# A change to a kernel

A Trainium2 kernel in Tile for eight cores. Each change is traced through the code before it is run; then its result is given, and at the end why.

## The inputs

From the reference program:

~~~python
kernel_name = 'mk_cond_seq_d1_seqx_r4_8a4a62'
~~~

The reference program's inputs, by name, type and shape, before any split over the cores:

~~~text
x: bfloat16 [16, 256, 256]
cond_1024: bfloat16 [16, 256]
L0_cond_adaln_mamba_w: bfloat16 [256, 768]
L0_cond_adaln_mamba_b: bfloat16 [768]
L0_cond_adaln_mlp_w: bfloat16 [256, 768]
L0_cond_adaln_mlp_b: bfloat16 [768]
L0_cond_mlp_w1: bfloat16 [256, 512]
L0_cond_mlp_w2: bfloat16 [256, 512]
L0_cond_mlp_w3: bfloat16 [512, 256]
L0_cond_fwd_in_w: bfloat16 [256, 1024]
L0_cond_fwd_xproj_w: bfloat16 [512, 640]
L0_cond_fwd_dt_bias: bfloat16 [512]
L0_cond_fwd_A_log: bfloat16 [512, 64]
L0_cond_fwd_D: bfloat16 [512]
L0_cond_fwd_out_w: bfloat16 [512, 256]
L0_cond_bwd_in_w: bfloat16 [256, 1024]
L0_cond_bwd_xproj_w: bfloat16 [512, 640]
L0_cond_bwd_dt_bias: bfloat16 [512]
L0_cond_bwd_A_log: bfloat16 [512, 64]
L0_cond_bwd_D: bfloat16 [512]
L0_cond_bwd_out_w: bfloat16 [512, 256]
~~~

## The kernel

This version passes the check below.

~~~python
from concourse import mybir
BF = mybir.dt.bfloat16
F32 = mybir.dt.float32
ALU = mybir.AluOpType
ACTF = mybir.ActivationFunctionType
ENG = mybir.EngineType
EPS = 1e-5
PRE = "L0_cond_"
DIRS = ("fwd", "bwd")
T = 512
L = 256
TC = 8
def input_shard_spec():
    ax = ("core_a", "core_b", "hbm")
    return {"x": (ax, None, None), "cond_1024": (ax, None)}
def kernel(tc, ins, outs):
    nc = tc.nc
    W = {k[len(PRE):]: v[:] for k, v in ins.items() if k.startswith(PRE)}
    x, cond, out = ins["x"][:], ins["cond_1024"][:], outs[0][:]
    with tc.sbuf_pool(name="const", bufs=1) as cp:
        IJ = cp.tile([128, 3, 128], BF, name="IJ")
        M32 = cp.tile([128, 32], BF, name="M32")
        M64 = cp.tile([128, 64], BF, name="M64")
        ones = cp.tile([1, 128], BF, name="ones")
        nc.gpsimd.memset(IJ[:], 0.0)
        def diag(ap, n, base, step):
            nc.gpsimd.affine_select(out=ap, in_=ap, pattern=[[step, n]], compare_op=ALU.not_equal, fill=1.0, base=base, channel_multiplier=1)
        diag(IJ[:, 0, :], 128, 0, -1)
        diag(IJ[:, 1, 0:64], 64, -63, 1)
        diag(IJ[:, 1, 64:128], 64, -127, 1)
        diag(IJ[:, 2, 64:128], 64, 0, -1)
        diag(IJ[:, 2, 0:64], 64, -64, -1)
        nc.gpsimd.memset(M32[:], 0.0)
        for l in range(4):
            diag(M32[:], 32, -32 * l, -1)
        nc.gpsimd.memset(M64[:], 0.0)
        for l in range(2):
            diag(M64[:], 64, -64 * l, -1)
        nc.gpsimd.memset(ones[:], 1.0)
        mhalf = cp.tile([128, 4], F32, name="mhalf")
        nc.gpsimd.memset(mhalf[:], -0.5)
        xt = cp.tile([128, 4, 256], BF, name="xt")
        ow, dD = {}, {}
        xs, sz, dtX, Ut, Ax, dcb, yg, ysb, CT, bc = {}, {}, {}, {}, {}, {}, {}, {}, {}, {}
        for d in DIRS:
            xs[d] = cp.tile([128, 4, T], BF, name=f"xs_{d}")
            sz[d] = cp.tile([128, 4, T], BF, name=f"sz_{d}")
            dtX[d] = cp.tile([128, 8, L], BF, name=f"dtX_{d}")
            Ut[d] = cp.tile([128, 4, 512], BF, name=f"Ut_{d}")
            Ax[d] = cp.tile([128, 2, 8, 64], BF, name=f"Ax_{d}")
            dcb[d] = cp.tile([128, 4, 64], BF, name=f"dcb_{d}")
            CT[d] = cp.tile([128, L], BF, name=f"CT_{d}")
            bc[d] = cp.tile([128, 4, 128], BF, name=f"bc_{d}")
            ysb[d] = cp.tile([128, 4, 512], BF, name=f"ysb_{d}")
            dD[d] = cp.tile([128, 4, 128], BF, name=f"dD_{d}")
            ow[d] = cp.tile([128, 4, 256], BF, name=f"ow_{d}")
        g1 = cp.tile([128, 256], F32, name="g1")
        g2 = cp.tile([128, 256], F32, name="g2")
        m2 = cp.tile([128, 4, 2], F32, name="m2")
        def layernorm(pool, src, name):
            st = pool.tile([128, 4, 6], F32, name=f"st_{name}")
            mv = pool.tile([128, 4, 2], F32, name=f"mv_{name}")
            rs = pool.tile([128, 4], F32, name=f"rs_{name}")
            xn = pool.tile([128, 4, 256], BF, name=f"xn_{name}")
            for k in range(4):
                nc.vector.bn_stats(out=st[:, k, :], in_=src[:, k, :])
                nc.vector.bn_aggr(out=mv[:, k, :], in_=st[:, k, :])
            nc.vector.tensor_scalar(out=rs[:], in0=mv[:, :, 1], scalar1=EPS, scalar2=None, op0=ALU.add)
            nc.gpsimd.tensor_tensor(out=rs[:], in0=rs[:], in1=mhalf[:], op=ALU.pow)
            for k in range(4):
                nc.vector.tensor_scalar(out=xn[:, k, :], in0=src[:, k, :], scalar1=mv[:, k, 0:1], scalar2=rs[:, k:k + 1], op0=ALU.subtract, op1=ALU.mult)
            return xn
        CH = [1, 2, 2, 2, 4, 4, 4, 4] + [TC] * 29
        CT0 = [1 + sum(CH[:c]) for c in range(len(CH))]
        CHUNK = [0] + [c for c, n in enumerate(CH) for _ in range(n)]
        GN = [min(8, 16 // n) for n in CH]
        NB = [32 // g for g in GN]
        END = [sum(NB[:c + 1]) for c in range(len(CH))]
        ORDER = [(c, f, g0, r) for c, n in enumerate(CH) for f in range(2) for g0 in range(0, 8, GN[c]) for r in range(2)]
        Bx, E, A, Y, H, TMP, Cx = {}, {}, {}, {}, {}, {}, {}
        with (
            tc.sbuf_pool(name="early", bufs=1) as ep,
            tc.psum_pool(name="psA", bufs=2) as psA,
            tc.manual_schedule(engines={ENG.PE, ENG.DVE, ENG.Activation, ENG.Pool}),
        ):
            emitted = 0
            def make_B(d, tb, h, lo, hi, eng):
                if lo == 0:
                    Bx[d, tb, h] = ep.tile([128, 32, 64], BF, name=f"Bx_{d}", bufs=2)
                n = hi - lo
                eng.tensor_tensor(out=Bx[d, tb, h][:, lo:hi], in0=bc[d][:, tb, 0:64].unsqueeze(1).to_broadcast([128, n, 64]), in1=M64[:, 32 * h + lo:32 * h + hi].unsqueeze(2).to_broadcast([128, n, 64]), op=ALU.mult)
            def put_C(d, tb, h):
                view = Cx[d, h][:].rearrange("p (t s) -> p t s", s=65)[:, :, 32 * h]
                t0 = tb * 64 + h * 32
                nc.gpsimd.tensor_copy(out=view, in_=CT[d][:, t0:t0 + 32])
            def make_E(d, c, eng):
                e = E[d, c] = ep.tile([128, 8, TC, 32], BF, name=f"E_{d}", bufs=2)
                n, t0 = CH[c], CT0[c]
                eng.tensor_tensor(out=e[:, :, 0:n], in0=dtX[d][:, :, t0:t0 + n].unsqueeze(3).to_broadcast([128, 8, n, 32]), in1=M32[:].unsqueeze(1).unsqueeze(1).to_broadcast([128, 8, n, 32]), op=ALU.mult)
            def bank():
                nonlocal emitted
                if emitted >= len(ORDER):
                    return
                c, f, g0, r = ORDER[emitted]
                emitted += 1
                d, n = DIRS[f], CH[c]
                G = GN[c]
                if g0 == 0 and r == 0:
                    A[d, c] = ep.tile([128, TC, 512], BF, name=f"A_{d}", bufs=3)
                ag = psA.tile([128, 512], F32, name="arg")
                R = slice(r * 64, r * 64 + 64)
                for g in range(G):
                    for b in range(2):
                        nc.tensor.matmul(ag[b * 64:b * 64 + 64, g * 32 * n:(g + 1) * 32 * n], lhsT=Ax[d][R, b, g0 + g, :], rhs=E[d, c][R, g0 + g, 0:n].rearrange("p t e -> p (t e)"), start=True, stop=True)
                o = A[d, c][:, 0:n].rearrange("p t (g r e) -> p g t r e", g=8, r=2)[:, g0:g0 + G, :, r, :]
                nc.scalar.activation(out=o, in_=ag[:, 0:G * n * 32].rearrange("p (g t e) -> p g t e", g=G, t=n), func=ACTF.Exp, scale=-1.0)
                if g0 + G == 8 and r == 1 and c + 2 < len(CH):
                    make_E(d, c + 2, nc.gpsimd)
            adw, inx, inz, xpw, alog, dtb, Dk, adT, adr, hT, dtbf = {}, {}, {}, {}, {}, {}, {}, {}, {}, {}, {}
            for s in ("mamba", "mlp"):
                adw[s] = ep.tile([128, 2, 768], BF, name=f"adw_{s}")
                adT[s] = ep.tile([128, 4], BF, name=f"adT_{s}")
                adr[s] = ep.tile([1, 256], BF, name=f"adr_{s}")
            for d in DIRS:
                inz[d] = ep.tile([128, 2, 512], BF, name=f"inz_{d}")
                xpw[d] = ep.tile([128, 4, 640], BF, name=f"xpw_{d}")
                hT[d] = ep.tile([128, 2, 4, 2, 64], BF, name=f"hT_{d}")
                Dk[d] = ep.tile([128, 4], BF, name=f"Dk_{d}")
            cT = ep.tile([128, 2, 2], BF, name="cT")
            cB = ep.tile([128, 2, 2, 64], BF, name="cB")
            S = ep.tile([128, 2, 2, 128], BF, name="S")
            u, dt = sz, ysb
            def modvec(ps, s, m):
                for c in range(4):
                    o = ps[:, 2 * c:2 * c + 2]
                    for k in range(2):
                        nc.tensor.matmul(o, lhsT=adw[s][:, k, c * 128:(c + 1) * 128], rhs=cT[:, k, :], start=(k == 0), stop=(k == 1))
                pv = ps[:, 0:8].rearrange("p (c b) -> p c b", c=4)
                nc.vector.tensor_tensor(out=m[:], in0=pv, in1=adT[s][:].unsqueeze(2).to_broadcast([128, 4, 2]), op=ALU.add)
                nc.vector.tensor_scalar(out=m[:, 2:4, :], in0=m[:, 2:4, :], scalar1=1.0, scalar2=None, op0=ALU.add)
            def gate(s, g):
                ps = psA.tile([128, 512], F32, name="arg")
                for k in range(2):
                    nc.tensor.matmul(ps[:, :256], lhsT=cB[:, k].rearrange("p b i -> p (b i)"), rhs=adw[s][:, k, 512:768], start=(k == 0), stop=False)
                nc.tensor.matmul(ps[:, :256], lhsT=ones[:], rhs=adr[s][:], start=False, stop=True)
                nc.scalar.activation(out=g[:], in_=ps[:, :256], func=ACTF.Copy)
            def zproj(d, m):
                ps = psA.tile([128, 512], F32, name="arg")
                for k in range(2):
                    nc.tensor.matmul(ps[:], lhsT=inz[d][:, k, m * 128:(m + 1) * 128], rhs=hT[d][:, k].rearrange("p a b t -> p (a b t)"), start=(k == 0), stop=(k == 1))
                nc.scalar.activation(out=sz[d][:, m, :], in_=ps[:], func=ACTF.Copy)
            def permute_rest(d, dg):
                ps = psA.tile([128, 512], F32, name="arg")
                tok = dt[d][:, dg, :].rearrange("p (k b i) -> p k b i", k=4, b=2)
                for jj in range(2):
                    for b in range(2):
                        nc.tensor.matmul(ps[:, jj * 192:(jj + 1) * 192], lhsT=S[:, jj, b, :], rhs=tok[:, 1:4, 1 - b, :], start=(b == 0), stop=(b == 1))
                nc.scalar.activation(out=dtX[d][:, 2 * dg:2 * dg + 2, 64:256], in_=ps[:, 0:384].rearrange("p (g t) -> p g t", g=2), func=ACTF.Copy)
            def c_state(ps, d, lo, hi):
                n = (hi - lo) * 64
                for b in range(2):
                    for k in range(4):
                        nc.tensor.matmul(ps[b * 64:(b + 1) * 64, 0:n], lhsT=xpw[d][:, k, 576:640], rhs=xs[d][:, k, :].rearrange("p (k b i) -> p k b i", k=4, b=2)[:, lo:hi, 1 - b, :], start=(k == 0), stop=(k == 3))
                return CT[d][:, lo * 64:hi * 64], ps[:, 0:n]
            def c_rest(d):
                o, i_ = c_state(psA.tile([128, 512], F32, name="arg"), d, 1, 4)
                nc.scalar.activation(out=o, in_=i_, func=ACTF.Copy)
            def u_tok(ps, d, tb):
                for m in range(4):
                    nc.tensor.matmul(ps[:, m * 128:(m + 1) * 128], lhsT=u[d][:, m, tb * 128:(tb + 1) * 128], rhs=IJ[:, 0, :], start=True, stop=True)
            def u_rest(d, tb):
                ps = psA.tile([128, 512], F32, name="arg")
                u_tok(ps, d, tb)
                nc.scalar.activation(out=Ut[d][:, tb, :], in_=ps[:], func=ACTF.Copy)
            with (
                tc.sbuf_pool(name="pre", bufs=1) as pp,
                tc.psum_pool(name="psP", bufs=6) as ps0,
            ):
                def misc():
                    return ps0.tile([128, 512], F32, name="misc")
                def load(eng, dst, src):
                    eng.dma_start(out=dst, in_=src)
                def kp(w):
                    return w.rearrange("(k p) n -> p k n", p=128)
                c2 = pp.tile([2, 256], BF, name="c2")
                for d in DIRS:
                    inx[d] = pp.tile([128, 2, 512], BF, name=f"inx_{d}")
                    alog[d] = pp.tile([128, 4, 64], BF, name=f"alog_{d}")
                    dtb[d] = pp.tile([128, 4], BF, name=f"dtb_{d}")
                load(nc.scalar, c2[:], cond)
                load(nc.sync, xt[0:64], x[1].rearrange("(k p) d -> p k d", p=64))
                load(nc.scalar, xt[64:128], x[0].rearrange("(k p) d -> p k d", p=64))
                load(nc.sync, adw["mamba"][:], kp(W["adaln_mamba_w"]))
                load(nc.scalar, adT["mamba"][:], W["adaln_mamba_b"][0:512].rearrange("(k p) -> p k", p=128))
                for d in DIRS:
                    load(nc.sync, alog[d][:], kp(W[f"{d}_A_log"]))
                for d in DIRS:
                    load(nc.sync, inx[d][:], kp(W[f"{d}_in_w"][:, 0:512]))
                for d in DIRS:
                    load(nc.scalar, dtb[d][:], W[f"{d}_dt_bias"].rearrange("(k p) -> p k", p=128))
                for d in DIRS:
                    load(nc.sync, xpw[d][:], kp(W[f"{d}_xproj_w"]))
                for d in DIRS:
                    load(nc.sync, inz[d][:], kp(W[f"{d}_in_w"][:, 512:1024]))
                load(nc.sync, adw["mlp"][:], kp(W["adaln_mlp_w"]))
                for s in ("mamba", "mlp"):
                    load(nc.sync, adr[s][:], W[f"adaln_{s}_b"][512:768].unsqueeze(0))
                load(nc.sync, adT["mlp"][:], W["adaln_mlp_b"][0:512].rearrange("(k p) -> p k", p=128))
                for d in DIRS:
                    load(nc.sync, Dk[d][:], W[f"{d}_D"].rearrange("(k p) -> p k", p=128))
                for d in DIRS:
                    load(nc.sync, ow[d][:], kp(W[f"{d}_out_w"]))
                wz = ysb["fwd"][:, 0, :]
                nc.vector.memset(wz, 0.0)
                def warm(n, cols=512):
                    ps = misc()
                    for _ in range(n):
                        nc.tensor.matmul(ps[:, 0:cols], lhsT=wz[:, 0:128], rhs=wz[:, 0:cols], start=True, stop=True)
                warm(8)
                st = pp.tile([128, 4, 6], F32, name="st")
                mv = pp.tile([128, 4, 2], F32, name="mv")
                rs = pp.tile([128, 4], F32, name="rs")
                xn = pp.tile([128, 4, 256], BF, name="xn")
                nc.gpsimd.memset(S[:], 0.0)
                for jj in range(2):
                    for b in range(2):
                        nc.gpsimd.tensor_copy(out=S[:, jj, b, :].rearrange("p (r c e) -> p r c e", r=2, c=2)[:, :, b, :], in_=IJ[:, 0, jj * 64:jj * 64 + 64].rearrange("p (r e) -> p r e", r=2))
                ps = misc()
                for k in range(2):
                    nc.tensor.matmul(ps[:, 2 * k:2 * k + 2], lhsT=c2[:, k * 128:(k + 1) * 128], rhs=IJ[0:2, 2, 64:66], start=True, stop=True)
                for bp in range(2):
                    nc.vector.tensor_copy(out=cT[:, :, bp], in_=ps[:, 0:4].rearrange("p (k b) -> p k b", k=2)[:, :, 1 - bp])
                for k in range(4):
                    nc.vector.bn_stats(out=st[:, k, :], in_=xt[:, k, :])
                    nc.vector.bn_aggr(out=mv[:, k, :], in_=st[:, k, :])
                nc.vector.tensor_scalar(out=rs[:], in0=mv[:, :, 1], scalar1=EPS, scalar2=None, op0=ALU.add)
                nc.gpsimd.tensor_tensor(out=rs[:], in0=rs[:], in1=mhalf[:], op=ALU.pow)
                m1 = pp.tile([128, 4, 2], F32, name="m1")
                modvec(misc(), "mamba", m1)
                for k in range(4):
                    nc.vector.tensor_scalar(out=xn[:, k, :], in0=xt[:, k, :], scalar1=mv[:, k, 0:1], scalar2=rs[:, k:k + 1], op0=ALU.subtract, op1=ALU.mult)
                Ae = {d: pp.tile([128, 4, 64], BF, name=f"Ae_{d}") for d in DIRS}
                for d in DIRS:
                    nc.scalar.activation(out=Ae[d][:], in_=alog[d][:], func=ACTF.Exp)
                nc.scalar.preload_act_table(ACTF.Silu)
                warm(6)
                def spread_A(d):
                    for b in range(2):
                        ps = misc()
                        for jj in range(2):
                            nc.tensor.matmul(ps[:, jj * 256:(jj + 1) * 256], lhsT=S[:, jj, b, :], rhs=Ae[d][:].rearrange("p g s -> p (g s)"), start=True, stop=True)
                        nc.scalar.activation(out=Ax[d][:, b].rearrange("p (g j) s -> p j g s", j=2), in_=ps[:].rearrange("p (j g s) -> p j g s", j=2, g=4), func=ACTF.Copy)
                for f, d in enumerate(DIRS):
                    for dm in range(2):
                        ps = misc()
                        for tb in range(4):
                            o = (tb, 3 - tb)[f]
                            nc.tensor.matmul(ps[:, o * 128:(o + 1) * 128], lhsT=xn[:, tb, dm * 128:(dm + 1) * 128], rhs=IJ[:, f, :], start=True, stop=True)
                        for bp in range(2):
                            o = hT[d][:, dm, :, bp, :]
                            i_ = ps[:].rearrange("p (k b i) -> p k b i", k=4, b=2)[:, :, bp, :]
                            if bp == 0:
                                nc.vector.tensor_scalar(out=o, in0=i_, scalar1=m1[:, 2 + dm, bp:bp + 1], scalar2=m1[:, dm, bp:bp + 1], op0=ALU.mult, op1=ALU.add)
                            else:
                                nc.scalar.activation(out=o, in_=i_, func=ACTF.Identity, scale=m1[:, 2 + dm, bp:bp + 1], bias=m1[:, dm, bp:bp + 1])
                warm(3)
                for d in DIRS:
                    for m in range(4):
                        ps = misc()
                        for k in range(2):
                            nc.tensor.matmul(ps[:], lhsT=inx[d][:, k, m * 128:(m + 1) * 128], rhs=hT[d][:, k].rearrange("p a b t -> p (a b t)"), start=(k == 0), stop=(k == 1))
                        nc.scalar.activation(out=xs[d][:, m, :], in_=ps[:], func=ACTF.Silu)
                for d in DIRS:
                    dtbf[d] = pp.tile([128, 4], F32, name=f"dtbf_{d}")
                    nc.vector.tensor_copy(out=dtbf[d][:], in_=dtb[d][:])
                for d in DIRS:
                    for h in range(2):
                        Cx[d, h] = ep.tile([128, 32 * 65], BF, name=f"Cx_{d}{h}")
                        nc.gpsimd.memset(Cx[d, h][:], 0.0)
                def xproj(d, o, m, lo, hi):
                    for k in range(4):
                        nc.tensor.matmul(o, lhsT=xpw[d][:, k, m * 128:(m + 1) * 128], rhs=xs[d][:, k, lo:hi], start=(k == 0), stop=(k == 3))
                def soft(d, m, lo, hi, i_):
                    nc.scalar.activation(out=dt[d][:, m, lo:hi], in_=i_, func=ACTF.Softplus, bias=dtbf[d][:, m:m + 1])
                def bc_tok(d, lo, hi):
                    ps = misc()
                    for tb in range(lo, hi):
                        for k in range(4):
                            nc.tensor.matmul(ps[:, tb * 128:(tb + 1) * 128], lhsT=xs[d][:, k, tb * 128:(tb + 1) * 128], rhs=xpw[d][:, k, 512:640], start=(k == 0), stop=(k == 3))
                    nc.vector.tensor_copy(out=bc[d][:, lo:hi].rearrange("p a b -> p (a b)"), in_=ps[:, lo * 128:hi * 128])
                def permute0(d):
                    ps = misc()
                    for g in range(8):
                        tok = dt[d][:, g // 2, 0:128].rearrange("p (b i) -> p b i", b=2)
                        for b in range(2):
                            nc.tensor.matmul(ps[:, g * 64:(g + 1) * 64], lhsT=S[:, g % 2, b, :], rhs=tok[:, 1 - b, :], start=(b == 0), stop=(b == 1))
                    nc.vector.tensor_copy(out=dtX[d][:, :, 0:64], in_=ps[:].rearrange("p (g t) -> p g t", g=8))
                for d in DIRS:
                    ps = misc()
                    for m in range(4):
                        xproj(d, ps[:, m * 128:(m + 1) * 128], m, 0, 128)
                    for m in range(4):
                        soft(d, m, 0, 128, ps[:, m * 128:(m + 1) * 128])
                    nc.vector.tensor_tensor(out=u[d][:, :, 0:128], in0=dt[d][:, :, 0:128], in1=xs[d][:, :, 0:128], op=ALU.mult)
                for d in DIRS:
                    for m in range(4):
                        ps = misc()
                        xproj(d, ps[:, 0:384], m, 128, 512)
                        soft(d, m, 128, 512, ps[:, 0:384])
                    permute0(d)
                    make_E(d, 0, nc.vector)
                    bc_tok(d, 0, 1)
                    make_B(d, 0, 0, 0, 8, nc.vector)
                    ps = misc()
                    u_tok(ps, d, 0)
                    nc.vector.tensor_copy(out=Ut[d][:, 0, :], in_=ps[:])
                    spread_A(d)
                for d in DIRS:
                    make_E(d, 1, nc.vector)
                for _ in range(END[0]):
                    bank()
                for d in DIRS:
                    o, i_ = c_state(misc(), d, 0, 1)
                    nc.vector.tensor_copy(out=o, in_=i_)
                    put_C(d, 0, 0)
                for _ in range(NB[1]):
                    bank()
                for d in DIRS:
                    make_B(d, 0, 0, 8, 32, nc.gpsimd)
                for d in DIRS:
                    bc_tok(d, 1, 4)
                    prod = pp.tile([128, 4, 64], F32, name="prod")
                    cb = pp.tile([128, 4], F32, name="cb")
                    nc.vector.tensor_tensor(out=prod[:], in0=bc[d][:, :, 0:64], in1=bc[d][:, :, 64:128], op=ALU.mult)
                    nc.vector.tensor_reduce(out=cb[:], in_=prod[:], axis=mybir.AxisListType.X, op=ALU.add)
                    nc.vector.tensor_tensor(out=dcb[d][:], in0=M64[:].unsqueeze(1).to_broadcast([128, 4, 64]), in1=cb[:].unsqueeze(2).to_broadcast([128, 4, 64]), op=ALU.mult)
                for d in DIRS:
                    nc.vector.tensor_tensor(out=u[d][:, :, 128:512], in0=dt[d][:, :, 128:512], in1=xs[d][:, :, 128:512], op=ALU.mult)
            with (
                tc.sbuf_pool(name="scan", bufs=1, reuse_waits="tile") as sp,
                tc.psum_pool(name="psS", bufs=2, reuse_waits="tile") as ps1,
            ):
                def outer(d, t):
                    H[d, t] = ps1.tile([128, 512], F32, name=f"H_{d}")
                    tb, tt = divmod(t, 64)
                    h, i = divmod(tt, 32)
                    for b in range(2):
                        q = slice((1 - b) * 64, (1 - b) * 64 + 64)
                        nc.tensor.matmul(H[d, t][b * 64:b * 64 + 64, :], lhsT=Bx[d, tb, h][q, i, :], rhs=Ut[d][q, tb, :], start=True, stop=(t == 0))
                def cbterm(tb):
                    for f, d in enumerate(DIRS):
                        Y[d, tb] = ps1.tile([128, 512], F32, name=f"Y_{d}", bufs=1)
                        for b in range(2):
                            q = slice((1 - b) * 64, (1 - b) * 64 + 64)
                            p = b ^ f
                            nc.tensor.matmul(Y[d, tb][p * 64:p * 64 + 64, :], lhsT=dcb[d][q, tb, :], rhs=Ut[d][q, tb, :], start=True, stop=False)
                def cterm(t, b):
                    tb, tt = divmod(t, 64)
                    h, i = divmod(tt, 32)
                    q = slice(b * 64, b * 64 + 64)
                    for f, d in enumerate(DIRS):
                        p = b ^ f
                        nc.tensor.matmul(Y[d, tb][p * 64:p * 64 + 64, :], lhsT=Cx[d, h][q, i * 64:(i + 1) * 64], rhs=TMP[d, t][q, :], start=False, stop=(tt == 63))
                    if b == 1:
                        return
                    if tt == 63:
                        for d in DIRS:
                            nc.scalar.activation(out=ysb[d][:, tb, :], in_=Y[d, tb][:], func=ACTF.Copy)
                    if tt % 32 == 31 and tb + 1 < 4:
                        for d in DIRS:
                            make_B(d, tb + 1, h, 0, 32, nc.gpsimd)
                            put_C(d, tb + 1, h)
                LEAD = 4
                for t in (1, 0):
                    for d in DIRS:
                        outer(d, t)
                pend = [(t, b) for t in range(1, L) for b in (1, 0)]
                hold = 10
                def drain(t):
                    nonlocal hold
                    if hold > 0:
                        hold -= 1
                        if hold == 4:
                            cbterm(pend[0][0] // 64)
                        return
                    for _ in range(2 if pend and pend[0][0] < t - 1 else 1):
                        if not pend or pend[0][0] >= t:
                            return
                        ct, b = pend.pop(0)
                        cterm(ct, b)
                        if ct % 64 == 63 and b == 0:
                            hold = 8
                            return
                def late_pool():
                    for d in DIRS:
                        put_C(d, 0, 1)
                        make_B(d, 0, 1, 0, 32, nc.gpsimd)
                def late_misc():
                    nc.gpsimd.tensor_copy(out=cB[:], in_=cT[:].unsqueeze(3).to_broadcast([128, 2, 2, 64]))
                    for d in DIRS:
                        nc.gpsimd.tensor_tensor(out=dD[d][:], in0=IJ[:, 0:1, :].to_broadcast([128, 4, 128]), in1=Dk[d][:].unsqueeze(2).to_broadcast([128, 4, 128]), op=ALU.mult)
                def modvec2():
                    modvec(psA.tile([128, 512], F32, name="arg"), "mlp", m2)
                jobs = [(12 + 2 * (4 * f + m), permute_rest, (d, m)) for f, d in enumerate(DIRS) for m in range(4)]
                jobs += [(28, c_rest, (d,)) for d in DIRS]
                jobs += [(32 + 6 * tb, u_rest, (d, tb)) for tb in range(1, 4) for d in DIRS]
                jobs += [(66 + 4 * (4 * f + m), zproj, (d, m)) for f, d in enumerate(DIRS) for m in range(4)]
                jobs += [(120, modvec2, ()), (132, gate, ("mamba", g1)), (136, gate, ("mlp", g2))]
                silu_done = False
                last = 0
                for t in range(1, L):
                    if t == 14:
                        late_pool()
                    if t == 100:
                        late_misc()
                    for f, d in enumerate(DIRS):
                        tmp = TMP[d, t] = sp.tile([128, 512], BF, name=f"tmp_{d}", bufs=8)
                        c = CHUNK[t]
                        i = t - CT0[c]
                        nc.vector.tensor_tensor(out=tmp[:], in0=H[d, t - 1][:], in1=A[d, c][:, i, :], op=ALU.mult)
                        if t + 1 < L:
                            if t + 2 < L:
                                outer(d, t + 1)
                            for b in range(2):
                                q = slice(b * 64, b * 64 + 64)
                                nc.tensor.matmul(H[d, t][q, :], lhsT=IJ[q, 0, b * 64:b * 64 + 64], rhs=tmp[q, :], start=False, stop=True)
                        if jobs and jobs[0][0] <= t and 2 * t + f >= last + 3 and hold == 0:
                            last = 2 * t + f
                            _, fn, args = jobs.pop(0)
                            fn(*args)
                            continue
                        drain(t)
                        goal = END[c] + (NB[c + 1] * (2 * i + f + 1) // (2 * CH[c]) if c + 1 < len(CH) else 0)
                        pair = emitted < len(ORDER) and ORDER[emitted][3] == f
                        for _ in range(2 if emitted < goal + LEAD else pair):
                            if emitted < len(ORDER) and ORDER[emitted][0] <= CHUNK[t - 1] + 2:
                                bank()
                        if emitted == len(ORDER) and not silu_done:
                            silu_done = True
                            for e in DIRS:
                                nc.scalar.activation(out=sz[e][:], in_=sz[e][:], func=ACTF.Silu)
                while pend:
                    drain(L + 1)
        with (
            tc.sbuf_pool(name="tail", bufs=1, reuse_waits="tile") as tp,
            tc.psum_pool(name="psT", bufs=6, reuse_waits="tile") as ps2,
        ):
            def tmisc():
                return ps2.tile([128, 512], F32, name="tmisc")
            w1 = tp.tile([128, 2, 512], BF, name="w1")
            w2 = tp.tile([128, 2, 512], BF, name="w2")
            w3 = tp.tile([128, 4, 256], BF, name="w3")
            nc.sync.dma_start(out=w1[:], in_=W["mlp_w1"].rearrange("(k p) n -> p k n", p=128))
            nc.sync.dma_start(out=w2[:], in_=W["mlp_w2"].rearrange("(k p) n -> p k n", p=128))
            nc.sync.dma_start(out=w3[:], in_=W["mlp_w3"].rearrange("(k p) n -> p k n", p=128))
            for f, d in enumerate(DIRS):
                yg[d] = tp.tile([128, 4, T], BF, name=f"yg_{d}")
                for tb in range(4):
                    ps = tmisc()
                    for dg in range(4):
                        o = ps[:, dg * 128:(dg + 1) * 128]
                        nc.tensor.matmul(o, lhsT=ysb[d][:, tb, dg * 128:(dg + 1) * 128], rhs=IJ[:, (2, 0)[f], :], start=True, stop=False)
                        nc.tensor.matmul(o, lhsT=dD[d][:, dg, :], rhs=xs[d][:, dg, tb * 128:(tb + 1) * 128], start=False, stop=True)
                    s = slice(tb * 128, (tb + 1) * 128)
                    nc.vector.tensor_tensor(out=yg[d][:, :, s], in0=ps[:].rearrange("p (g t) -> p g t", g=4), in1=sz[d][:, :, s], op=ALU.mult)
            ob = tp.tile([128, 4, 256], BF, name="ob")
            for k in range(4):
                ps = tmisc()
                for dg in range(4):
                    nc.tensor.matmul(ps[:, :256], lhsT=yg["bwd"][:, dg, k * 128:(k + 1) * 128], rhs=ow["bwd"][:, dg, :], start=(dg == 0), stop=(dg == 3))
                nc.vector.tensor_copy(out=ob[:, k, :], in_=ps[:, :256])
            x1 = tp.tile([128, 4, 256], F32, name="x1")
            for k in range(4):
                ps = tmisc()
                nc.tensor.matmul(ps[:, :256], lhsT=IJ[:, 1, :], rhs=ob[:, 3 - k, :], start=True, stop=False)
                for dg in range(4):
                    nc.tensor.matmul(ps[:, :256], lhsT=yg["fwd"][:, dg, k * 128:(k + 1) * 128], rhs=ow["fwd"][:, dg, :], start=False, stop=(dg == 3))
                nc.vector.tensor_tensor(out=x1[:, k, :], in0=ps[:, :256], in1=g1[:], op=ALU.mult)
                nc.vector.tensor_tensor(out=x1[:, k, :], in0=x1[:, k, :], in1=xt[:, k, :], op=ALU.add)
            xn2 = layernorm(tp, x1, "ln2")
            h2T = tp.tile([128, 2, 4, 128], BF, name="h2T")
            for dm in range(2):
                ps = tmisc()
                for tb in range(4):
                    nc.tensor.matmul(ps[:, tb * 128:(tb + 1) * 128], lhsT=xn2[:, tb, dm * 128:(dm + 1) * 128], rhs=IJ[:, 0, :], start=True, stop=True)
                for bp in range(2):
                    s = slice(bp * 64, bp * 64 + 64)
                    nc.vector.tensor_scalar(out=h2T[:, dm, :, s], in0=ps[:].rearrange("p (k t) -> p k t", k=4)[:, :, s], scalar1=m2[:, 2 + dm, bp:bp + 1], scalar2=m2[:, dm, bp:bp + 1], op0=ALU.mult, op1=ALU.add)
            gT = tp.tile([128, 4, T], BF, name="gT")
            for m in range(4):
                p1 = tmisc()
                for k in range(2):
                    nc.tensor.matmul(p1[:], lhsT=w1[:, k, m * 128:(m + 1) * 128], rhs=h2T[:, k].rearrange("p a b -> p (a b)"), start=(k == 0), stop=(k == 1))
                sg1 = tp.tile([128, T], BF, name="sg1", bufs=2)
                nc.scalar.activation(out=sg1[:], in_=p1[:], func=ACTF.Silu)
                p2 = tmisc()
                for k in range(2):
                    nc.tensor.matmul(p2[:], lhsT=w2[:, k, m * 128:(m + 1) * 128], rhs=h2T[:, k].rearrange("p a b -> p (a b)"), start=(k == 0), stop=(k == 1))
                nc.vector.tensor_tensor(out=gT[:, m, :], in0=p2[:], in1=sg1[:], op=ALU.mult)
            fin = tp.tile([128, 4, 256], BF, name="fin")
            for k in range(4):
                ps = tmisc()
                for m in range(4):
                    nc.tensor.matmul(ps[:, :256], lhsT=gT[:, m, k * 128:(k + 1) * 128], rhs=w3[:, m, :], start=(m == 0), stop=(m == 3))
                ft = tp.tile([128, 256], F32, name="ft", bufs=2)
                nc.vector.tensor_tensor(out=ft[:], in0=ps[:, :256], in1=g2[:], op=ALU.mult)
                nc.vector.tensor_tensor(out=fin[:, k, :], in0=ft[:], in1=x1[:, k, :], op=ALU.add)
            every = tp.tile([128, 8, 1024], BF, name="every")
            with tc.collective(replica_groups=[list(range(8))], shared_outs=[every[:]], sems=1) as cc:
                (recv,) = cc.sems
                cc.remote_dma_broadcast_einops(every[:], fin[:].rearrange("p k d -> p (k d)"), remote_sem=recv, repeat="R p f -> S p R f")
                cc.wait_inc(recv, 16, acquire=[every[:]])
            for r in range(8):
                for bp in range(2):
                    eng = (nc.sync, nc.scalar)[(r + bp) % 2]
                    eng.dma_start(out=out[2 * r + 1 - bp].rearrange("(k p) d -> p k d", p=64), in_=every[bp * 64:bp * 64 + 64, r, :].rearrange("p (k d) -> p k d", k=4))
~~~

## The check

Each version is built for the chip and then run in the instruction-level simulator with its race detector on. The run must end, and the outputs must be finite and agree with the reference within bounds. A version can fail by a data race, a semaphore race, a deadlock, NaN or inf, wrong values, a read of memory that it has not written, or a refusal by the build. The simulator fills memory that was never written with NaN and refuses most reads of bytes that still belong to an earlier tile. Tile gives a tile its slot at its first write; tiles of one tag take their slots in the order in which the code first writes them, while other ready work may be reordered; a deadlock over slots is found when the kernel is built. The race detector takes semaphore waits and drains, with what follows from them, as order. Queue order serves between TensorE's matmuls and transposes, except in the row-tile case below; on another engine it does not order a compute instruction's write after an earlier compute instruction's read, whatever the distance. It also counts as data races, when nothing orders them, two engines on one PSUM bank and 32-partition quadrant, reads included; two matmuls from different row tiles of one tiling mode into one bank and quadrant; and two Pool instructions in which different Q7 cores both read or both write the same 16 partitions, the cores being counted from each operand's start partition. A wait on an engine's compute instruction covers its earlier compute instructions. Most reads of SBUF or PSUM bytes last written under another tensor's name are refused, padding included.

## Change 1, to the kernel above

~~~diff
--- before.py
+++ after.py
@@ -243,13 +243,15 @@
                 for d in DIRS:
                     nc.scalar.activation(out=Ae[d][:], in_=alog[d][:], func=ACTF.Exp)
                 nc.scalar.preload_act_table(ACTF.Silu)
-                warm(6)
                 def spread_A(d):
                     for b in range(2):
                         ps = misc()
                         for jj in range(2):
                             nc.tensor.matmul(ps[:, jj * 256:(jj + 1) * 256], lhsT=S[:, jj, b, :], rhs=Ae[d][:].rearrange("p g s -> p (g s)"), start=True, stop=True)
                         nc.scalar.activation(out=Ax[d][:, b].rearrange("p (g j) s -> p j g s", j=2), in_=ps[:].rearrange("p (j g s) -> p j g s", j=2, g=4), func=ACTF.Copy)
+                for d in DIRS:
+                    spread_A(d)
+                warm(4)
                 for f, d in enumerate(DIRS):
                     for dm in range(2):
                         ps = misc()
@@ -314,26 +316,26 @@
                     ps = misc()
                     u_tok(ps, d, 0)
                     nc.vector.tensor_copy(out=Ut[d][:, 0, :], in_=ps[:])
-                    spread_A(d)
                 for d in DIRS:
                     make_E(d, 1, nc.vector)
+                for d in DIRS:
+                    o, i_ = c_state(misc(), d, 0, 1)
+                    nc.vector.tensor_copy(out=o, in_=i_)
+                for d in DIRS:
+                    bc_tok(d, 1, 4)
+                    prod = pp.tile([128, 4, 64], F32, name=f"prod_{d}")
+                    cb = pp.tile([128, 4], F32, name=f"cb_{d}")
+                    nc.vector.tensor_tensor(out=prod[:], in0=bc[d][:, :, 0:64], in1=bc[d][:, :, 64:128], op=ALU.mult)
+                    nc.vector.tensor_reduce(out=cb[:], in_=prod[:], axis=mybir.AxisListType.X, op=ALU.add)
+                    nc.vector.tensor_tensor(out=dcb[d][:], in0=M64[:].unsqueeze(1).to_broadcast([128, 4, 64]), in1=cb[:].unsqueeze(2).to_broadcast([128, 4, 64]), op=ALU.mult)
                 for _ in range(END[0]):
                     bank()
                 for d in DIRS:
-                    o, i_ = c_state(misc(), d, 0, 1)
-                    nc.vector.tensor_copy(out=o, in_=i_)
                     put_C(d, 0, 0)
                 for _ in range(NB[1]):
                     bank()
                 for d in DIRS:
                     make_B(d, 0, 0, 8, 32, nc.gpsimd)
-                for d in DIRS:
-                    bc_tok(d, 1, 4)
-                    prod = pp.tile([128, 4, 64], F32, name="prod")
-                    cb = pp.tile([128, 4], F32, name="cb")
-                    nc.vector.tensor_tensor(out=prod[:], in0=bc[d][:, :, 0:64], in1=bc[d][:, :, 64:128], op=ALU.mult)
-                    nc.vector.tensor_reduce(out=cb[:], in_=prod[:], axis=mybir.AxisListType.X, op=ALU.add)
-                    nc.vector.tensor_tensor(out=dcb[d][:], in0=M64[:].unsqueeze(1).to_broadcast([128, 4, 64]), in1=cb[:].unsqueeze(2).to_broadcast([128, 4, 64]), op=ALU.mult)
                 for d in DIRS:
                     nc.vector.tensor_tensor(out=u[d][:, :, 128:512], in0=dt[d][:, :, 128:512], in1=xs[d][:, :, 128:512], op=ALU.mult)
             with (
@@ -376,21 +378,42 @@
                         outer(d, t)
                 pend = [(t, b) for t in range(1, L) for b in (1, 0)]
                 hold = 10
-                def drain(t):
+                def can_c(t):
+                    return hold == 0 and pend and pend[0][0] < t
+                def next_c():
                     nonlocal hold
+                    ct, b = pend.pop(0)
+                    cterm(ct, b)
+                    if ct % 64 == 63 and b == 0:
+                        hold = 8
+                def can_a(t):
+                    return emitted < len(ORDER) and ORDER[emitted][0] <= CHUNK[t - 1] + 2
+                def unit(t, f, goal):
+                    nonlocal hold
+                    n = 2 * t + f
                     if hold > 0:
                         hold -= 1
                         if hold == 4:
                             cbterm(pend[0][0] // 64)
-                        return
-                    for _ in range(2 if pend and pend[0][0] < t - 1 else 1):
-                        if not pend or pend[0][0] >= t:
-                            return
-                        ct, b = pend.pop(0)
-                        cterm(ct, b)
-                        if ct % 64 == 63 and b == 0:
-                            hold = 8
-                            return
+                    late = goal + LEAD - emitted
+                    if not can_c(t):
+                        nC, nA = 0, 2 if late > -8 else 0
+                    else:
+                        lag = n - 2 * pend[0][0] - 3 + pend[0][1]
+                        match = can_a(t) and ORDER[emitted][3] == f
+                        nC, nA = 1, 1 if match else 0
+                        if lag >= 2 and (late <= -2 or n % 4 == 0 or lag >= 8):
+                            nC, nA = 2, (0 if late <= -2 else nA)
+                        elif not match and (late > 2 or n % 4 == 2 and late > 0):
+                            nA = 2
+                        elif late > 3 and (n % 4 == 2 or t < 24 or late > 6):
+                            nA = 2
+                    for _ in range(nC):
+                        if can_c(t):
+                            next_c()
+                    for _ in range(nA):
+                        if can_a(t):
+                            bank()
                 def late_pool():
                     for d in DIRS:
                         put_C(d, 0, 1)
@@ -413,6 +436,8 @@
                         late_pool()
                     if t == 100:
                         late_misc()
+                    while emitted < END[CHUNK[t]]:
+                        bank()
                     for f, d in enumerate(DIRS):
                         tmp = TMP[d, t] = sp.tile([128, 512], BF, name=f"tmp_{d}", bufs=8)
                         c = CHUNK[t]
@@ -424,23 +449,19 @@
                             for b in range(2):
                                 q = slice(b * 64, b * 64 + 64)
                                 nc.tensor.matmul(H[d, t][q, :], lhsT=IJ[q, 0, b * 64:b * 64 + 64], rhs=tmp[q, :], start=False, stop=True)
-                        if jobs and jobs[0][0] <= t and 2 * t + f >= last + 3 and hold == 0:
+                        if jobs and jobs[0][0] <= t and 2 * t + f >= last + 3 and hold == 0 and (not pend or 2 * t - 2 * pend[0][0] < 8):
                             last = 2 * t + f
                             _, fn, args = jobs.pop(0)
                             fn(*args)
                             continue
-                        drain(t)
                         goal = END[c] + (NB[c + 1] * (2 * i + f + 1) // (2 * CH[c]) if c + 1 < len(CH) else 0)
-                        pair = emitted < len(ORDER) and ORDER[emitted][3] == f
-                        for _ in range(2 if emitted < goal + LEAD else pair):
-                            if emitted < len(ORDER) and ORDER[emitted][0] <= CHUNK[t - 1] + 2:
-                                bank()
+                        unit(t, f, goal)
                         if emitted == len(ORDER) and not silu_done:
                             silu_done = True
                             for e in DIRS:
                                 nc.scalar.activation(out=sz[e][:], in_=sz[e][:], func=ACTF.Silu)
                 while pend:
-                    drain(L + 1)
+                    next_c()
         with (
             tc.sbuf_pool(name="tail", bufs=1, reuse_waits="tile") as tp,
             tc.psum_pool(name="psT", bufs=6, reuse_waits="tile") as ps2,
~~~

### Trace

1. Hunks in order.
 - Prologue: `spread_A` runs before the `hT` loop, and `warm(6)` becomes `warm(4)` after it (tag `misc`, `Ae`, `S`, `Ax`).
 - `c_state(.., 0, 1)`, `bc_tok(d, 1, 4)` and the `dcb` work move ahead of the first banks. `prod` and `cb` become per-direction tiles.
 - `drain` is replaced by `unit`, `can_c`, `next_c` and `can_a`. This touches `pend`, `hold`, `emitted`, the `tmp_{d}` ring of 8, `Y_{d}` and `arg`.
 - `while emitted < END[CHUNK[t]]: bank()` is added.
 - Jobs gain the gate `2 * t - 2 * pend[0][0] < 8`.
 - The closing loop calls `next_c()`, which ignores `hold`.

2. Moved `spread_A`: are its inputs written? `Ae` is written by the two Exp activations just above. `S` is written by the Pool memset and copies before `ps = misc()`. Its ACT copy runs after the Silu preload; the Trainium skill puts copy in every table set. Each of the four calls takes one of six `misc` banks and frees it by its own copy. `Ax` is read first in `bank()`, later. Closed.

3. Moved `c_state` and `bc_tok`: `xs` is complete after the Silu loop, and `xpw` is loaded. `CT[:, 0:64]` is still written before `put_C(d, 0, 0)`. The `dcb` product reads all four blocks of `bc`: block 0 from `bc_tok(d, 0, 1)`, blocks 1-3 from the call just above. PE, then DVE, in emission order, with six banks: no slot waits on a later instruction.

4. Space: `const` is about 60.7 KB, `early` about 125.7 KB, `pre` about 10 KB after gaining `prod` (1024 B) and `cb`. That is near 196 KB of about 213 KB. During the scan `pre` is gone and `tmp` takes 16 x 1024 B, near 203 KB, unchanged.

5. Does `unit` keep `tmp` slots free? `TMP[d, t]` reuses the slot of t-8, so both cterms of t-8 must be emitted before unit n = 2t. With j entries popped, `lag = n - j - 4`; the need j >= n - 16 means lag <= 12 at an even n.
 First trips: `hold` is 10 and falls one per unit from n=2. `hold == 4` at n=7 calls `cbterm(0)`. At n=11 hold reaches 0 and (1,1) pops at lag 7. n=12 is a multiple of 4, so it pops (1,0) and (2,1). Slot t=9 needs (1,0) by n=18, and it is out at n=12. Holds.

6. `emitted` for those trips: 8 on entry; n=2: 10; n=3: 12; n=4,5: 12 (chunk 3 exceeds `CHUNK[1] + 2`); n=6: 14; n=7: 16; n=10: 18; n=12: 19; n=13: 21. At t=24 (n=48) it would be 59 against END[8]=64, so the new `while` emits five more. Their `E` exists since chunk 6 ended. `A` of chunk 8 takes the slot of chunk 5, whose last reader is t=15. For ordinary banks, `CHUNK[t - 1] + 2` means A(c+2) takes the slot of A(c-1) only after its last read is emitted. No cycle.

7. Can the job gate postpone a producer past its reader? Job 1 runs at n=24 (j=16, ct=9, 24-18=6). At n=28, ct=10 gives 8: refused; that unit pops two. At n=29, ct=11 gives 6: job 2. At n=32 it is refused again, at n=33 job 3. The pattern is one job every four units: 37, 41, 45, 49, 53 finish the eight `permute_rest`, 57 and 61 run the two `c_rest`.

8. Readers of those: `put_C(d, 1, 0)` follows cterm (31,0), entry j=61. At n=65 at the very earliest (lag 0), and about n=70 with lag near 5, it comes after n=61, so `CT[:, 64:96]` is written. `make_E(fwd, 13)`, the first to read `dtX` from column 64, needs `emitted` 104. Chunk 11 banks need `CHUNK[t - 1] >= 9`, t >= 33 (n=66), after n=53. `u_rest` for tb=1 starts at t=38; `outer(64)` is emitted at t=63. Later blocks have wider margins. `zproj`, `modvec2` and `gate` are due from 66 to 136 with the loop running to 255. `zproj` overwrites `sz` only after every `u_rest`, by list order.

9. Middle trip, the hold after ct=63: no job is due from about t=52 to 66, and one extra pop in every four units brings lag below 2. (63,0) is j=125, popped near n=130. The eighth unit after it clears hold and pops at lag about 8. Any lag >= 8 pops two. Slot t=72 needs (64,0) before n=144; it is out by about n=139. Jobs are barred while t - ct >= 4. At ct=127 and 191 only `modvec2` can precede closely, at t=120: one lost unit, recovered.

10. The hold is one unit shorter: the old code returned when hold fell to 0, the new one pops in that unit. Does that race? `cbterm` writes Y half b^f from row tile 1-b, `cterm` writes the same half from row tile b, and queue order does not serve across row tiles. With no drain between them here, order must come from a round trip. With `cbterm` at n=7: the PE issues the H[fwd,4] matmul at n=8; DVE's tmp(5,fwd) at n=10 waits on it, covering `cbterm`; the PE's matmul for H[fwd,5] waits on that tmp. The first cterm is at n=11. For `cbterm` at an even n: H[bwd] at n+1, tmp and PE wait at n+3, cterm at n+4. Ordered by `in0=H[d, t - 1][:]` in both parities.

11. `Y` with one buffer: `cbterm` for the next block is emitted after the ACT copy into `ysb` at `tt == 63`, so its slot is freed by an earlier instruction. That copy overwrites `dt`, whose last reader, `permute_rest`, ran by n=53.

12. `Bx` and `Cx`: `make_B(tb+1, h)` follows cterm tt=31 or 63, after the outers reading the old slot are emitted. (31,0) near n=70 precedes `outer(64)` at n=126; (63,0) near n=130 precedes `outer(96)` at t=95. Closed.

13. End: `can_c` requires ct < t, so (255, b) remains for `while pend: next_c()`. No block boundary lies among the leftovers, so `cbterm(3)` has long run, and `pend` is never empty inside `unit`'s hold branch. The last chunk is forced complete by its first t, so `silu_done` fires inside the loop. When `emitted == len(ORDER)`, `can_a` short-circuits before indexing.

14. Weighing: no fault was found. The riskiest new access is the first `cterm` after the shortened hold, closed by the DVE multiply reading `H[d, t - 1]`; next is `c_rest` against `put_C`, 61 against at least 65. The bank counts past n=48 were followed less exactly, a small residue of doubt. The forecast is that the version passes.

Verdict before the run: it passes the check (chance of passing: 86 in 100).

### Result

The version passed the check.

## Why change 1 passed

A near version deadlocked:

~~~text
concourse.bass_interp.DeadlockException: Deadlock detected!
Tile E_bwd_2084 (needed by I-2085, InstTensorTensor from kernel.py::99) is waiting for a slot of tag 'E_bwd' (without tag= or offset=, a tile's tag is its name) of pool 'early' (bufs=2); all of that tag's slots are held by E_bwd_1621, E_bwd_1843.
Tile tmp_fwd_2005 (needed by I-2006, InstTensorTensor from kernel.py::443) is waiting for a slot of tag 'tmp_fwd' (without tag= or offset=, a tile's tag is its name) of pool 'scan' (bufs=8); all of that tag's slots are held by tmp_fwd_1688, tmp_fwd_1732, tmp_fwd_1767, tmp_fwd_1809, tmp_fwd_1845, tmp_fwd_1888, tmp_fwd_1922, tmp_fwd_1967.
[cut]
~~~

From that version to this one:

~~~diff
--- before.py
+++ after.py
@@ -403,9 +403,9 @@
                         match = can_a(t) and ORDER[emitted][3] == f
                         nC, nA = 1, 1 if match else 0
-                        if lag >= 2 and (late <= -2 or n % 4 == 0):
+                        if lag >= 2 and (late <= -2 or n % 4 == 0 or lag >= 8):
                             nC, nA = 2, (0 if late <= -2 else nA)
                         elif not match and (late > 2 or n % 4 == 2 and late > 0):
                             nA = 2
-                        elif late > 3 and n % 4 == 2:
+                        elif late > 3 and (n % 4 == 2 or t < 24 or late > 6):
                             nA = 2
                     for _ in range(nC):
@@ -437,4 +437,6 @@
                     if t == 100:
                         late_misc()
+                    while emitted < END[CHUNK[t]]:
+                        bank()
                     for f, d in enumerate(DIRS):
                         tmp = TMP[d, t] = sp.tile([128, 512], BF, name=f"tmp_{d}", bufs=8)
@@ -448,5 +450,5 @@
                                 q = slice(b * 64, b * 64 + 64)
                                 nc.tensor.matmul(H[d, t][q, :], lhsT=IJ[q, 0, b * 64:b * 64 + 64], rhs=tmp[q, :], start=False, stop=True)
-                        if jobs and jobs[0][0] <= t and 2 * t + f >= last + 3 and hold == 0:
+                        if jobs and jobs[0][0] <= t and 2 * t + f >= last + 3 and hold == 0 and (not pend or 2 * t - 2 * pend[0][0] < 8):
                             last = 2 * t + f
                             _, fn, args = jobs.pop(0)
~~~

The easiest place to break is the ring `tmp = TMP[d, t] = sp.tile(..., bufs=8)`. Tile t needs the slot of t-8, whose last readers are both cterms of t-8. By the given rule, Tile grants a slot at first write and finds slot deadlocks while building. If those cterms are emitted after the multiply of t, the multiply waits for readers behind it.

At unit n = 2t, at least n-16 entries of `pend` must be out, so `lag` may reach 12. `or lag >= 8` pops two. The gate `2 * t - 2 * pend[0][0] < 8` stops a job, which pops nothing through its `continue`, from running when the drain is behind. Recounting from the loop: n=28 and n=32 refuse the job, and each pops two by the older `n % 4 == 0` term, at lag 5.

The near version had neither term. Its message shows `tmp_fwd_2005` waiting with all eight `tmp_fwd` slots held. `E_bwd_2084`, with a later id, is likely stuck behind it, since banks and cterms share PE order; the message is cut.

A unit that pops two skips the branches that set `nA = 2`, so the `late` terms and `while emitted < END[CHUNK[t]]: bank()` secure `A`: at t=24 `emitted` is 59 against 64, and five banks are forced. What happens without that loop alone was not run.

On a chip. No chip run of this version is shown, and a pass in the simulator leaves that open.

The trace in hindsight. The forecast was right. Steps 5, 7 and 9 decided it: `lag` at most 12, the refused jobs, and the two pops after a hold; step 6's count of 59 against 64 recounts exactly. Step 13 is false in "No block boundary lies among the leftovers": (255, 0) always remains, and 255 % 64 is 63, so `next_c` sets `hold = 8` there. Nothing after it reads `hold`, because the closing loop ignores it. Step 4's `pre` counts to about 11 KB after the gain; 10 KB is its size before it, and the space still suffices. The pass settles step 14's doubt about counts past n=48 for this build, and under the detector the shortened hold of step 10.

To carry over. When a change reschedules the last readers of a tile ring by hand, count the worst lag of those readers against `bufs`, including trips where another job takes the turn and the stall after each block.
